# Values matmuls issued in pairs of steps, with softmax-sum completion and layer 1 output pieces moved later

A Trainium2 kernel in raw Bass, reviewed for correctness before it was run.

## The reference

~~~python
import numpy as np
import jax
import jax.numpy as jnp
def _softmax(x, axis=-1):
    return jax.nn.softmax(x, axis=axis)
def _gelu(x):
    return jax.nn.gelu(x, approximate=True)
def _silu(x):
    return jax.nn.silu(x)
def _sigmoid(x):
    return jax.nn.sigmoid(x)
def _layernorm(x, axis=-1, eps=1e-05):
    m = jnp.mean(x, axis=axis, keepdims=True)
    v = jnp.var(x, axis=axis, keepdims=True)
    return (x - m) / jnp.sqrt(v + eps)
def _scatter_add(tgt, idx, src, axis=0):
    return tgt.at[idx].add(src)
def _segment_sum(src, seg, n):
    return jax.ops.segment_sum(src, seg, n)
kernel_name = 'mk_conv_seq_d4_conv_nchw512_r2_ae8121'
def setup_inputs(seed: int=0):
    np.random.seed(seed)
    _w = jnp.asarray
    def _rec_inputs():
        import jax
        import jax.numpy as jnp
        _gk = jax.random.key(seed)
        x = -0.0003929 + 0.9999 * jax.random.normal(jax.random.fold_in(_gk, 1), (8, 256, 32, 32), jnp.float32)
        return x
    x = _rec_inputs()
    def _L0_conv_setup():
        import jax, jax.numpy as jnp
        import numpy as np
        NUM_HEADS = 8
        NUM_GROUPS = 32
        EPS = 1e-05
        def group_norm(x, scale, bias):
            B, C, H, W = x.shape
            xr = x.reshape(B, NUM_GROUPS, C // NUM_GROUPS, H, W)
            mean = xr.mean(axis=(2, 3, 4), keepdims=True)
            var = xr.var(axis=(2, 3, 4), keepdims=True)
            xn = ((xr - mean) * jax.lax.rsqrt(var + EPS)).reshape(B, C, H, W)
            return xn * scale[None, :, None, None] + bias[None, :, None, None]
        key = jax.random.key(seed)
        ks = jax.random.split(key, 4)
        B, C, H, W = (8, 256, 32, 32)
        x = jax.random.normal(ks[0], (B, C, H, W), dtype=jnp.float32)
        gn_scale = jnp.ones((C,), dtype=jnp.float32)
        gn_bias = jnp.zeros((C,), dtype=jnp.float32)
        qkv_w = jax.random.normal(ks[1], (3 * C, C), dtype=jnp.float32) * C ** (-0.5)
        qkv_b = jnp.zeros((3 * C,), dtype=jnp.float32)
        proj_w = jax.random.normal(ks[2], (C, C), dtype=jnp.float32) * C ** (-0.5)
        proj_b = jnp.zeros((C,), dtype=jnp.float32)
        return {'x': x, 'gn_scale': gn_scale, 'gn_bias': gn_bias, 'qkv_w': qkv_w, 'qkv_b': qkv_b, 'proj_w': proj_w, 'proj_b': proj_b}
    _L0_conv_all = _L0_conv_setup()
    _L0_conv_in = {k: v for k, v in _L0_conv_all.items() if k in ('gn_scale', 'gn_bias', 'qkv_w', 'qkv_b', 'proj_w', 'proj_b')}
    del _L0_conv_all
    def _L1_conv_setup():
        import jax, jax.numpy as jnp
        import numpy as np
        H_CH = 32
        key = jax.random.key(seed)
        k0, k1, k2, k3 = jax.random.split(key, 4)
        inputs = jax.random.normal(k0, (8, 256, 32, 32), dtype=jnp.float32)
        Wa = jax.random.normal(k1, (192, 256), dtype=jnp.float32) * 0.05
        Wo = jax.random.normal(k2, (256, 128), dtype=jnp.float32) * 0.05
        gamma = jax.random.normal(k3, (1,), dtype=jnp.float32) * 0.1
        return {'inputs': inputs, 'Wa': Wa, 'Wo': Wo, 'gamma': gamma}
    _L1_conv_all = _L1_conv_setup()
    _L1_conv_in = {k: v for k, v in _L1_conv_all.items() if k in ('Wa', 'Wo', 'gamma')}
    del _L1_conv_all
    def _L2_conv_setup():
        import jax, jax.numpy as jnp
        import numpy as np
        GROUPS = 8
        NUM_HEADS = 8
        EPS = 1e-05
        def _group_norm(x, weight, bias):
            B, C, H, W = x.shape
            xg = x.reshape(B, GROUPS, C // GROUPS, H, W)
            mean = jnp.mean(xg, axis=(2, 3, 4), keepdims=True)
            var = jnp.var(xg, axis=(2, 3, 4), keepdims=True)
            xg = (xg - mean) * jax.lax.rsqrt(var + EPS)
            xn = xg.reshape(B, C, H, W)
            return xn * weight[None, :, None, None] + bias[None, :, None, None]
        key = jax.random.key(seed)
        ks = jax.random.split(key, 5)
        B, C, H, W = (8, 256, 32, 32)
        x = jax.random.normal(ks[0], (B, C, H, W), dtype=jnp.float32)
        gn_weight = jnp.ones((C,), dtype=jnp.float32)
        gn_bias = jnp.zeros((C,), dtype=jnp.float32)
        qkv_weight = jax.random.normal(ks[1], (3 * C, C), dtype=jnp.float32) * (1.0 / np.sqrt(C))
        qkv_bias = jax.random.normal(ks[2], (3 * C,), dtype=jnp.float32) * 0.02
        proj_weight = jax.random.normal(ks[3], (C, C), dtype=jnp.float32) * (1.0 / np.sqrt(C))
        proj_bias = jax.random.normal(ks[4], (C,), dtype=jnp.float32) * 0.02
        return {'x': x, 'gn_weight': gn_weight, 'gn_bias': gn_bias, 'qkv_weight': qkv_weight, 'qkv_bias': qkv_bias, 'proj_weight': proj_weight, 'proj_bias': proj_bias}
    _L2_conv_all = _L2_conv_setup()
    _L2_conv_in = {k: v for k, v in _L2_conv_all.items() if k in ('gn_weight', 'gn_bias', 'qkv_weight', 'qkv_bias', 'proj_weight', 'proj_bias')}
    del _L2_conv_all
    def _L3_conv_setup():
        import jax, jax.numpy as jnp
        import numpy as np
        GROUPS = 8
        HEADS = 8
        EPS = 1e-05
        def group_norm(x, gamma, beta):
            b, c, h, w = x.shape
            xg = x.reshape(b, GROUPS, c // GROUPS, h, w)
            mu = xg.mean(axis=(2, 3, 4), keepdims=True)
            var = xg.var(axis=(2, 3, 4), keepdims=True)
            xn = (xg - mu) / jnp.sqrt(var + EPS)
            xn = xn.reshape(b, c, h, w)
            return xn * gamma[None, :, None, None] + beta[None, :, None, None]
        key = jax.random.key(seed)
        ks = jax.random.split(key, 3)
        b, c, h, w = (8, 256, 32, 32)
        x = jax.random.normal(ks[0], (b, c, h, w), dtype=jnp.float32)
        gamma = jnp.ones((c,), dtype=jnp.float32)
        beta = jnp.zeros((c,), dtype=jnp.float32)
        w_qkv = jax.random.normal(ks[1], (3 * c, c), dtype=jnp.float32) * c ** (-0.5)
        w_out = jax.random.normal(ks[2], (c, c), dtype=jnp.float32) * c ** (-0.5)
        b_out = jnp.zeros((c,), dtype=jnp.float32)
        return {'x': x, 'gamma': gamma, 'beta': beta, 'w_qkv': w_qkv, 'w_out': w_out, 'b_out': b_out}
    _L3_conv_all = _L3_conv_setup()
    _L3_conv_in = {k: v for k, v in _L3_conv_all.items() if k in ('gamma', 'beta', 'w_qkv', 'w_out', 'b_out')}
    del _L3_conv_all
    return {'x': x, 'L0_conv_gn_scale': _L0_conv_in['gn_scale'], 'L0_conv_gn_bias': _L0_conv_in['gn_bias'], 'L0_conv_qkv_w': _L0_conv_in['qkv_w'], 'L0_conv_qkv_b': _L0_conv_in['qkv_b'], 'L0_conv_proj_w': _L0_conv_in['proj_w'], 'L0_conv_proj_b': _L0_conv_in['proj_b'], 'L1_conv_Wa': _L1_conv_in['Wa'], 'L1_conv_Wo': _L1_conv_in['Wo'], 'L1_conv_gamma': _L1_conv_in['gamma'], 'L2_conv_gn_weight': _L2_conv_in['gn_weight'], 'L2_conv_gn_bias': _L2_conv_in['gn_bias'], 'L2_conv_qkv_weight': _L2_conv_in['qkv_weight'], 'L2_conv_qkv_bias': _L2_conv_in['qkv_bias'], 'L2_conv_proj_weight': _L2_conv_in['proj_weight'], 'L2_conv_proj_bias': _L2_conv_in['proj_bias'], 'L3_conv_gamma': _L3_conv_in['gamma'], 'L3_conv_beta': _L3_conv_in['beta'], 'L3_conv_w_qkv': _L3_conv_in['w_qkv'], 'L3_conv_w_out': _L3_conv_in['w_out'], 'L3_conv_b_out': _L3_conv_in['b_out']}
def reference(x, L0_conv_gn_scale, L0_conv_gn_bias, L0_conv_qkv_w, L0_conv_qkv_b, L0_conv_proj_w, L0_conv_proj_b, L1_conv_Wa, L1_conv_Wo, L1_conv_gamma, L2_conv_gn_weight, L2_conv_gn_bias, L2_conv_qkv_weight, L2_conv_qkv_bias, L2_conv_proj_weight, L2_conv_proj_bias, L3_conv_gamma, L3_conv_beta, L3_conv_w_qkv, L3_conv_w_out, L3_conv_b_out):
    import jax
    import jax.numpy as jnp
    def _L0_conv_ref(x, gn_scale, gn_bias, qkv_w, qkv_b, proj_w, proj_b):
        import jax, jax.numpy as jnp
        import numpy as np
        NUM_HEADS = 8
        NUM_GROUPS = 32
        EPS = 1e-05
        def group_norm(x, scale, bias):
            B, C, H, W = x.shape
            xr = x.reshape(B, NUM_GROUPS, C // NUM_GROUPS, H, W)
            mean = xr.mean(axis=(2, 3, 4), keepdims=True)
            var = xr.var(axis=(2, 3, 4), keepdims=True)
            xn = ((xr - mean) * jax.lax.rsqrt(var + EPS)).reshape(B, C, H, W)
            return xn * scale[None, :, None, None] + bias[None, :, None, None]
        B, C, H, W = x.shape
        N = H * W
        dh = C // NUM_HEADS
        h = group_norm(x, gn_scale, gn_bias)
        qkv = jnp.einsum('bchw,oc->bohw', h, qkv_w) + qkv_b[None, :, None, None]
        qkv = qkv.reshape(B, 3, C, N)
        q = qkv[:, 0].reshape(B, NUM_HEADS, dh, N)
        k = qkv[:, 1].reshape(B, NUM_HEADS, dh, N)
        v = qkv[:, 2].reshape(B, NUM_HEADS, dh, N)
        attn = jnp.einsum('bhcn,bhdn->bhcd', q, k) * dh ** (-0.5)
        attn = jax.nn.softmax(attn, axis=-1)
        out = jnp.einsum('bhcd,bhdn->bhcn', attn, v).reshape(B, C, H, W)
        out = jnp.einsum('bchw,oc->bohw', out, proj_w) + proj_b[None, :, None, None]
        return x + out
    def _L1_conv_ref(inputs, Wa, Wo, gamma):
        import jax, jax.numpy as jnp
        import numpy as np
        H_CH = 32
        bs, c, height, width = inputs.shape
        hc = H_CH
        w = jnp.einsum('oi,bihw->bohw', Wa, inputs)
        query = w[:, :hc].reshape(bs, hc, height * width)
        key_ = w[:, hc:2 * hc].reshape(bs, hc, -1)
        value = w[:, 2 * hc:].reshape(bs, c // 2, -1)
        s = jnp.einsum('bcn,bcm->bnm', query, key_)
        attn = jax.nn.softmax(s, axis=2)
        y = jnp.einsum('bcm,bnm->bcn', value, attn)
        y = y.reshape(bs, c // 2, height, width)
        o = jnp.einsum('oi,bihw->bohw', Wo, y) * gamma[0] + inputs
        return o
    def _L2_conv_ref(x, gn_weight, gn_bias, qkv_weight, qkv_bias, proj_weight, proj_bias):
        import jax, jax.numpy as jnp
        import numpy as np
        GROUPS = 8
        NUM_HEADS = 8
        EPS = 1e-05
        def _group_norm(x, weight, bias):
            B, C, H, W = x.shape
            xg = x.reshape(B, GROUPS, C // GROUPS, H, W)
            mean = jnp.mean(xg, axis=(2, 3, 4), keepdims=True)
            var = jnp.var(xg, axis=(2, 3, 4), keepdims=True)
            xg = (xg - mean) * jax.lax.rsqrt(var + EPS)
            xn = xg.reshape(B, C, H, W)
            return xn * weight[None, :, None, None] + bias[None, :, None, None]
        B, C, H, W = x.shape
        hd = C // NUM_HEADS
        h = _group_norm(x, gn_weight, gn_bias)
        qkv = jnp.einsum('bchw,oc->bohw', h, qkv_weight) + qkv_bias[None, :, None, None]
        qkv = qkv.reshape(B, 3, NUM_HEADS, hd, H * W)
        q, k, v = (qkv[:, 0], qkv[:, 1], qkv[:, 2])
        attn = jnp.einsum('bncd,bncf->bndf', q, k) * hd ** (-0.5)
        attn = jax.nn.softmax(attn, axis=-1)
        out = jnp.einsum('bndf,bncf->bncd', attn, v)
        out = out.reshape(B, C, H, W)
        proj = jnp.einsum('bchw,oc->bohw', out, proj_weight) + proj_bias[None, :, None, None]
        return x + proj
    def _L3_conv_ref(x, gamma, beta, w_qkv, w_out, b_out):
        import jax, jax.numpy as jnp
        import numpy as np
        GROUPS = 8
        HEADS = 8
        EPS = 1e-05
        def group_norm(x, gamma, beta):
            b, c, h, w = x.shape
            xg = x.reshape(b, GROUPS, c // GROUPS, h, w)
            mu = xg.mean(axis=(2, 3, 4), keepdims=True)
            var = xg.var(axis=(2, 3, 4), keepdims=True)
            xn = (xg - mu) / jnp.sqrt(var + EPS)
            xn = xn.reshape(b, c, h, w)
            return xn * gamma[None, :, None, None] + beta[None, :, None, None]
        b, c, h, w = x.shape
        n = h * w
        dim_head = c // HEADS
        scale = dim_head ** (-0.5)
        xn = group_norm(x, gamma, beta)
        xf = xn.reshape(b, c, n)
        qkv = jnp.einsum('oc,bcn->bon', w_qkv, xf)
        q, k, v = jnp.split(qkv, 3, axis=1)
        q = q.reshape(b, HEADS, dim_head, n) * scale
        k = k.reshape(b, HEADS, dim_head, n)
        v = v.reshape(b, HEADS, dim_head, n)
        sim = jnp.einsum('bhdi,bhdj->bhij', q, k)
        attn = jax.nn.softmax(sim, axis=-1)
        out = jnp.einsum('bhij,bhdj->bhid', attn, v)
        out = out.transpose(0, 1, 3, 2).reshape(b, c, n)
        out = jnp.einsum('oc,bcn->bon', w_out, out) + b_out[None, :, None]
        return out.reshape(b, c, h, w) + xn
    def _gn(v, G=32, eps=1e-05):
        B_, C_, H_, W_ = v.shape
        g = v.reshape(B_, G, C_ // G, H_, W_)
        m = jnp.mean(g, axis=(2, 3, 4), keepdims=True)
        s = jnp.var(g, axis=(2, 3, 4), keepdims=True)
        return ((g - m) / jnp.sqrt(s + eps)).reshape(v.shape)
    def _ln_c(v, eps=1e-06):
        m = jnp.mean(v, axis=1, keepdims=True)
        s = jnp.var(v, axis=1, keepdims=True)
        return (v - m) / jnp.sqrt(s + eps)
    def _ln_t(v, eps=1e-05):
        m = jnp.mean(v, axis=-1, keepdims=True)
        s = jnp.var(v, axis=-1, keepdims=True)
        return (v - m) / jnp.sqrt(s + eps)
    def _to_tokens(v):
        B_, C_, H_, W_ = v.shape
        return v.reshape(B_, C_, H_ * W_).transpose(0, 2, 1)
    def _from_tokens(t, like):
        B_, C_, H_, W_ = like.shape
        return t.transpose(0, 2, 1).reshape(B_, C_, H_, W_)
    x = _L0_conv_ref(x, L0_conv_gn_scale, L0_conv_gn_bias, L0_conv_qkv_w, L0_conv_qkv_b, L0_conv_proj_w, L0_conv_proj_b)
    x = _L1_conv_ref(x, L1_conv_Wa, L1_conv_Wo, L1_conv_gamma)
    x = _L2_conv_ref(x, L2_conv_gn_weight, L2_conv_gn_bias, L2_conv_qkv_weight, L2_conv_qkv_bias, L2_conv_proj_weight, L2_conv_proj_bias)
    x = _L3_conv_ref(x, L3_conv_gamma, L3_conv_beta, L3_conv_w_qkv, L3_conv_w_out, L3_conv_b_out)
    return x
_drawn_inputs = setup_inputs
def setup_inputs(seed=0):
    import zlib
    import numpy as np
    out = dict(_drawn_inputs(seed))
    spreads = {'L0_conv_gn_scale': (1.0, 0.2),
     'L0_conv_gn_bias': (0.0, 0.1),
     'L0_conv_qkv_b': (0.0, 0.1),
     'L0_conv_proj_b': (0.0, 0.1),
     'L2_conv_gn_weight': (1.0, 0.2),
     'L2_conv_gn_bias': (0.0, 0.1),
     'L3_conv_gamma': (1.0, 0.2),
     'L3_conv_beta': (0.0, 0.1),
     'L3_conv_b_out': (0.0, 0.1)}
    factors = {'L2_conv_qkv_bias': 2.689, 'L2_conv_proj_bias': 2.932}
    for name, (base, spread) in spreads.items():
        noise = np.random.default_rng([zlib.crc32(name.encode()), seed]).standard_normal(out[name].shape)
        drawn = base * np.exp(spread * noise) if base else spread * noise
        out[name] = jnp.asarray(drawn.astype(out[name].dtype))
    for name, factor in factors.items():
        out[name] = (out[name] * factor).astype(out[name].dtype)
    return out
~~~

## The kernel before

This version passed the check below.

Parts that the change does not touch are left out, as marked.

~~~python
from contextlib import ExitStack
import concourse.bass as bass
from concourse import mybir
F32 = mybir.dt.float32
F32R = mybir.dt.float32r
BF16 = mybir.dt.bfloat16
ALU = mybir.AluOpType
ACT = mybir.ActivationFunctionType
AX_X = mybir.AxisListType.X
P = 128
B = 8
C = 256
N = 1024
T = C // P
HEADS = 8
DH = C // HEADS
HPT = P // DH
QW = 512
NQ = N // QW
KC = N // P
QT = QW // P
HC1 = 32
VC1 = C // 2
EPS = 1e-5
SCALE = float(DH) ** -0.5
SPLIT = 3 * DH
MAXROW = SPLIT
ROWS = MAXROW + 2 * HPT
SCORE_BANKS = 2
MAX_BANKS = 3
SIDE_BANKS = 2
PROB_SLOTS = 4
POOLED = 8
STEPS = {1: KC // HPT, 2: KC, 3: KC}
MAXIMA = {1: QT * NQ, 2: HPT * QT * NQ, 3: HPT * QT * NQ}
LAG = HPT
FINISH_AFTER = 4
INVERT_AFTER = 6
SCALE_AFTER = 9
SCALED = 16
LAST_PIECE = 30
COLS = {name: T * i for i, name in enumerate(
    ["gn0_scale", "gn0_bias", "bv0", "proj0_b", "gn2_scale", "gn2_bias", "bq2", "bk2", "bv2", "proj2_b",
     "gn3_scale", "gn3_bias", "proj3_b", "gamma1"])}
IDENT, MEAN8, MEAN32, ZERO = 0, P, 2 * P, 3 * P
CONST_COLS = 3 * P + T
def normalise(layer):
    return ([("stats", layer, t, i) for t in range(T) for i in range(NQ)]
            + [("norm", layer), ("side", layer, "mean"), ("power", layer)]
            + [("apply", layer, t, i) for t in range(T) for i in range(NQ)])
def split_operand(layer, m):
    return [x for i in range(NQ) for x in (("side", layer, "qk", m, i), ("stack", layer, m, i))]
def side(layer, what, n):
    return [("side", layer, what, i) for i in range(n)]
def channel_attention(first):
    if first:
        return (normalise(0) + side(0, "rows", 2) + side(0, "turn", KC // 2))
    return ([("side", 0, "gram"), ("side", 0, "keys"), [("side", 0, "logits"), ("softmax0",)]]
            + [("side", 0, x) for x in ("attv", "attb", "projb", "mix")] + side(0, "out", T * NQ))
def before_layer1():
    return split_operand(1, 0) + side(1, "v", 2)
def after_layer1(rest=True):
    more = split_operand(2, 0) + split_operand(2, 1) + side(2, "v", KC // 2)
    return side(1, "out", T * NQ) + [("save",)] + normalise(2) + (more if rest else [])
def chunks(piece):
    if piece[0] != "side":
        return 1
    return {"qk": T, "v": T, "out": 1 if piece[1] == 1 else T, "gram": KC, "keys": T, "mix": T}.get(piece[2], 1)
def cut(pieces):
    return [x for piece in pieces for x in [("begin", c) + piece[1:] for c in range(chunks(piece) - 1)] + [piece]]
def spread(first, last, pieces):
    pieces = cut(pieces)
    return [(first + (last - first) * (2 * i + 1) // (2 * len(pieces)), x) for i, x in enumerate(pieces)]
def group_sequence():
    end = LAST_PIECE
    out2, out3 = side(2, "out", T * NQ), side(3, "out", T * NQ) + [("store",)]
    out1 = after_layer1(False)
    early2, late2 = (split_operand(2, m) + split_operand(2, m + 1) for m in (0, 2))
    early3, late3 = (split_operand(3, m) + split_operand(3, m + 1) for m in (0, 2))
    rest0 = channel_attention(False)
    gram_to_logits, from_attv = rest0[:3], rest0[3:]
    def at(slots, pieces):
        return [*zip(slots, pieces)]
    def gap(pieces):
        return (None, None, pieces, [])
    def rows(layer, g, slot):
        return (layer, g, None, None, slot, slot)
    def layer2(prior, following):
        a, b, c = [], [], []
        if following:
            a += [(0, ("load",))] + at((10, 12, 14, 16, 17, 20, 23), normalise(0))
            b += at((0, 1, 2, 3), normalise(0)[-T * NQ:])
            b += spread(12, end, side(0, "rows", 2) + side(0, "turn", KC // 2) + gram_to_logits)
            c += from_attv + split_operand(1, 0)
        if prior:
            a += at((1, 2, 3, 4, 5, 8, 11, 15, 16, 17, 18), normalise(3))
            a += at((22, 23, 26, 27), cut([early3[0], early3[2]]))
            b += at((0, 1), (early3[1], early3[3])) + spread(4, 13, early3[4:])
            c += side(3, "v", KC // 2)
        a.append((21, ("reload",)))
        if following:
            c += side(1, "v", 2)
        after23 = [(3, 0, 8, 32, 0, 23), rows(3, 0, 27), (3, 1, 0, 8, 24, 31)] if prior else []
        return [(2, 1, a, [(2, 2, 8, 32, 0, 23), rows(2, 2, 27), (2, 3, 0, 8, 24, 31)]),
                (2, 2, b, [(2, 3, 8, 32, 0, 23), rows(2, 3, 27)] + ([(3, 0, 0, 8, 24, 31)] if prior else [])),
                (2, 3, spread(0, end, c), after23)]
    def layer2_begins(pieces):
        return (2, 0, pieces, [(2, 1, 0, 32, 0, 23), rows(2, 1, 27), (2, 2, 0, 8, 24, 31)])
    layer1 = [(1, 0, [], [(1, 1, 0, 8, 0, 3), rows(1, 1, 6)]), (1, 1, [], [])]
    first = ([gap([("load",)] + channel_attention(True) + rest0 + split_operand(1, 0) + side(1, "v", 2))] + layer1
             + [gap(after_layer1())] + [layer2_begins(spread(0, 20, late2))])
    second = (layer2(False, True) + [gap(out2)] + layer1 + [gap(after_layer1())]
              + [layer2_begins(spread(0, 20, late2))])
    steady = (layer2(True, True)
              + [(3, 0, spread(0, 14, late3) + spread(SCALED, end, out2),
                  [(3, 1, 8, 16, 0, 7), (1, 0, 0, 8, 8, 15), rows(1, 0, 19), (1, 1, 0, 8, 16, 23), rows(1, 1, 27),
                   (3, 1, 16, 24, 24, 31)]),
                 (1, 0, [], [(3, 1, 24, 32, 0, 7)]),
                 (1, 1, [], [rows(3, 1, 3), (3, 2, 0, 8, 0, 7)]),
                 (3, 1, at((12, 13, 14, 15, 16), out1[:T * NQ + 1])
                  + at((17, 17, 18, 18, 19, 21, 24, 28, 29, 30, 31), out1[T * NQ + 1:]),
                  [(3, 2, 8, 32, 0, 23), rows(3, 2, 27), (3, 3, 0, 8, 24, 31)]),
                 (3, 2, spread(0, 20, early2), [(3, 3, 8, 32, 0, 23), rows(3, 3, 27), (2, 0, 0, 8, 24, 31)]),
                 (3, 3, spread(0, end, side(2, "v", KC // 2)),
                  [(2, 0, 8, 32, 0, 23), rows(2, 0, 27), (2, 1, 0, 8, 24, 31)]),
                 (2, 0, spread(0, 14, late2) + spread(SCALED, end, out3),
                  [(2, 1, 8, 32, 0, 23), rows(2, 1, 27), (2, 2, 0, 8, 24, 31)])])
    end3 = [(3, 2, [], [(3, 3, 8, 32, 0, 23), rows(3, 3, 27)]), (3, 3, [], []), gap(out3)]
    last2 = (layer2(True, False)
             + [(3, 0, spread(0, 14, late3) + spread(SCALED, end, out2),
                 [(3, 1, 8, 32, 0, 23), rows(3, 1, 27), (3, 2, 0, 8, 24, 31)]),
                (3, 1, [], [(3, 2, 8, 32, 0, 23), rows(3, 2, 27), (3, 3, 0, 8, 24, 31)])] + end3)
    last3 = ([gap(normalise(3) + early3 + side(3, "v", KC // 2)),
              (3, 0, spread(0, 20, late3), [(3, 1, 0, 32, 0, 23), rows(3, 1, 27), (3, 2, 0, 8, 24, 31)]),
              (3, 1, [], [(3, 2, 8, 32, 0, 23), rows(3, 2, 27), (3, 3, 0, 8, 24, 31)])] + end3)
    return [first, second, steady, last2, last3]
RUNS = [1, 1, B - 2, 1, 1]
STEADY = 2
def flat(pieces):
    return [x for piece in pieces for x in (piece if isinstance(piece, list) else [piece])]
def plans():
    out, late, pending = [], [], []
    clock = 0
    def close(plan, pieces):
        while [x[0] for x in plan if x[0] in ("begin", "side")][-1:] == ["begin"]:
            plan += flat([pieces.pop(0)[1]])
    def advance(plan):
        x = late.pop(0)
        plan.append(x)
        if x[0] == "values" and x[3] == STEPS[x[1]] - 1:
            plan.append(("evacuate",) + x[1:3])
            pending.extend((clock + after, (kind,) + x[1:3]) for kind, after in
                           (("finish", FINISH_AFTER), ("invert", INVERT_AFTER), ("scale", SCALE_AFTER)))
    turns = group_sequence()
    for groups in turns:
        plan = []
        for at, (layer, g, pieces, maxima) in enumerate(groups):
            if layer is None:
                while late:
                    advance(plan)
                plan += [x for _, x in pending] + flat(cut(pieces))
                pending.clear()
                if at + 1 < len(groups):
                    to = groups[at + 1][:2]
                    plan += [("max",) + to + (a,) for a in range(MAXIMA[to[0]])] + [("split",) + to, ("maxrow",) + to]
                continue
            slots = STEPS[layer] * HPT
            pieces = sorted(pieces, key=lambda x: x[0])
            for slot in range(slots):
                s, j = slot // HPT, slot % HPT
                plan.append(("score", layer, g, s, j))
                late.append(("values", layer, g, s) if j == HPT - 1 else ("value", layer, g, s, j))
                turning = []
                for to_layer, to_g, start, stop, low, high in maxima:
                    if start is None:
                        if slot == low:
                            turning.append(("maxrow", to_layer, to_g))
                    elif low <= slot <= high:
                        of, n = high - low + 1, stop - start
                        plan += [("max", to_layer, to_g, start + a)
                                 for a in range(n * (slot - low) // of, n * (slot - low + 1) // of)]
                        if slot == high and stop == MAXIMA[to_layer]:
                            plan.append(("split", to_layer, to_g))
                while pending and pending[0][0] <= clock:
                    x = pending.pop(0)[1]
                    (turning if x[0] == "finish" else plan).append(x)
                while pieces and (pieces[0][0] <= slot or slot == slots - 1):
                    plan += flat([pieces.pop(0)[1]])
                if turning:
                    close(plan, pieces)
                    plan += turning
                while j == HPT - 1 and len(late) > LAG:
                    advance(plan)
                clock += 1
        events = [x for x in plan if x[0] in ("begin", "side")]
        assert all(("side",) + x[2:] in (y, ("side",) + y[2:]) for x, y in zip(events, events[1:]) if x[0] == "begin")
        out.append(plan)
    assert not late and not pending
    return out
class Events:
    def __init__(self, all_plans, events_of, weight=lambda e: 1):
        self.rank, self.events, self.weight = [], [], weight
        for plan in all_plans:
            events = [x for e in plan for x in events_of(e)]
            self.events.append(events)
            rank, n = {}, 0
            for e in events:
                n += weight(e)
                rank[e] = n
            self.rank.append(rank)
        self.total = [sum(weight(e) for e in events) for events in self.events]
        self.start = [sum(self.total[j] * RUNS[j] for j in range(i)) for i in range(len(all_plans))]
        self.ahead = 0 if self.start[STEADY] else 1
    def number(self, turn, e):
        return self.start[turn.n] + self.events[turn.n].index(e)
    def events_before(self, turn, here):
        return sum(turn.place[e] < turn.place[here] for e in self.events[turn.n])
    def slot(self, turn, e):
        assert self.total[STEADY] % PROB_SLOTS == 0
        return self.number(turn, e) % PROB_SLOTS
class Turn:
    def __init__(self, eng, all_plans, n, used=()):
        self.eng, self.n, self.plan = eng, n, all_plans[n]
        self.place = {}
        for i, e in enumerate(self.plan):
            self.place[e] = i
        self.base, self.used = {}, set()
        if n == STEADY:
            name = eng.engine.name
            self.values = [eng.alloc_register(f"awaited{i}_{name}") for i in range(2)]
            for i, events in enumerate(used):
                self.base[events] = eng.alloc_register(f"before{i}_{name}")
                eng.reg_mov(self.base[events], events.start[n] + events.ahead)
    def value(self, events, more):
        if self.n != STEADY:
            return events.start[self.n] + events.ahead + more
        self.used.add(events)
        assert events in self.base, events.events[self.n][:3]
        if more == 0:
            return self.base[events]
        self.values.reverse()
        self.eng.reg_add(self.values[0], self.base[events], more)
        return self.values[0]
    def before(self, events):
        return self.value(events, 0)
    def after(self, events, e, less=0):
        return self.value(events, events.rank[self.n][e] - less)
    def until(self, events, here):
        n = sum(events.weight(e) for e in events.events[self.n] if self.place[e] < self.place[here])
        return self.value(events, n)
    def last(self, events, any_of, here, at=None):
        ranks = [events.rank[self.n][e] for e in any_of
                 if e in events.rank[self.n] and self.place[at or e] < self.place[here]]
        if ranks:
            return self.value(events, max(ranks))
        prior = [self.n - 1] + ([self.n] if self.n == STEADY else [])
        back = [events.total[i] - events.rank[i][e] for i in prior for e in any_of
                if i >= 0 and e in events.rank[i]]
        return self.value(events, -min(back)) if back else None
    def steps_back(self, starts, start, n):
        i = starts.events[self.n].index(start) - n
        if i >= 0:
            return starts.events[self.n][i]
        prior = [self.n - 1] + ([self.n] if self.n == STEADY else [])
        found = {starts.events[k][i] for k in prior if k >= 0}
        assert len(found) <= 1
        return found.pop() if found else None
    def end(self):
        assert self.used == set(self.base), [x.events[self.n][:2] for x in set(self.base) - self.used]
        for events, register in self.base.items():
            self.eng.reg_add(register, register, events.total[self.n])
def build(nc, x, wqk0T, wv0, wp0T, rows0, waT1, woT1, wqkv2T, wp2T, wqkv3T, wp3T, cols, consts, scratch, out):
    PLANS = plans()
    def when(test, weight=lambda e: 1):
        return Events(PLANS, lambda e: [e] if test(e) else [], weight)
    LOADS_X = when(lambda e: e[0] == "load", lambda e: 16)
    SAVES = when(lambda e: e[0] == "save", lambda e: 16)
    RELOADS = when(lambda e: e[0] == "reload", lambda e: 16)
    STORES = when(lambda e: e[0] == "store", lambda e: 16)
    SIDE = when(lambda e: e[0] in ("side", "maxrow", "finish"))
    assert SIDE.total[STEADY] % SIDE_BANKS == 0
    def bank_of(n, e):
        return (SIDE.start[n] + SIDE.rank[n][e] - 1) % SIDE_BANKS
    class SideEvents(Events):
        def __init__(self, bank):
            by_turn = [[e for e in SIDE.events[n] if bank_of(n, e) == bank] for n in range(len(PLANS))]
            super().__init__(by_turn, lambda e: [e])
    SIDES = [SideEvents(bank) for bank in range(SIDE_BANKS)]
    MAXES = when(lambda e: e[0] == "max")
    SCORES = when(lambda e: e[0] == "score")
    VALUES = when(lambda e: e[0] == "values")
    GROUPS = when(lambda e: e[0] == "finish")
    EVACUATED = when(lambda e: e[0] == "evacuate")
    SCALES = when(lambda e: e[0] == "scale")
    INVERTS = when(lambda e: e[0] == "invert")
    SPLITS = when(lambda e: e[0] == "split")
    ROWS_PLACED = when(lambda e: e[0] == "maxrow", lambda e: 16)
    NORMS = when(lambda e: e[0] == "norm")
    SOFTMAX0 = when(lambda e: e[0] == "softmax0")
    PIECES = when(lambda e: e[0] == "side" and e[2] == "qk")
    STEP_STARTS = when(lambda e: e[0] == "score" and e[4] == 0)
    def adds(e):
        if e[0] != "values":
            return []
        _, layer, g, s = e
        tiles = range(HPT * s, HPT * (s + 1)) if layer == 1 else [s]
        return [("add", layer, g, a) for a in tiles if a and (layer == 1 or a < POOLED)]
    ADDS = Events(PLANS, adds)
    STACKED = [Events(PLANS, lambda e, s=s: [e] if e[0] == "stack" and e[-1] % 2 == s else [],
                      lambda e: 16 * (7 if e[1] == 1 else 3)) for s in range(2)]
    OWN = {"stats": 1, "norm": 1, "softmax0": 4, "split": 3, "invert": 1}
    def own_steps(e):
        if e[0] == "side":
            return 2 if e[2] == "mean" else 0
        return OWN.get(e[0], 0)
    VSTEPS = when(own_steps, own_steps)
    PSTEPS = when(lambda e: e[0] == "power", lambda e: 6 if e[1] == 0 else 3)
    ctx = ExitStack()
    with ctx:
        def sb(name, shape, dt=F32):
            return ctx.enter_context(nc.sbuf_tensor(name, shape, dt))
        def sem(name):
            return ctx.enter_context(nc.semaphore(name))
        wqk0_sb = sb("wqk0_sb", [P, T, 2 * C])
        wv0_sb = sb("wv0_sb", [P, T, C])
        wp_sb = {0: sb("wp0_sb", [P, T, C]), 2: sb("wp2_sb", [P, T, C]), 3: sb("wp3_sb", [P, T, C])}
        wa1_sb = sb("wa1_sb", [P, T, 2 * HC1 + VC1])
        wo1_sb = sb("wo1_sb", [P, C])
        wqkv_sb = {2: sb("wqkv2_sb", [P, T, 3 * C]), 3: sb("wqkv3_sb", [P, T, 3 * C])}
        rows0_sb = sb("rows0_sb", [1, 2 * C])
        cols_sb = sb("cols_sb", [P, len(COLS) * T])
        const_sb = sb("const_sb", [P, CONST_COLS])
        ident_bf = sb("ident_bf", [P, P], BF16)
        ones = sb("ones", [P, DH])
        half_power = sb("half_power", [P, T])
        n_power = sb("n_power", [P, T])
        count_n = sb("count_n", [1, 1])
        projb2 = sb("projb2", [P, T])
        xa = sb("xa", [P, T, N])
        xb = sb("xb", [P, T, N])
        at_ha = nc.sbuf_base
        ha = sb("ha", [P, T, N])
        qk1 = nc.alloc_sbuf_tensor_at("qk1", [P, T, N], F32R, offset=at_ha)
        hb = sb("hb", [P, T, N])
        images = {0: xa, 2: xa, 3: xb}
        normed = {0: ha, 2: ha, 3: hb}
        att = sb("att", [P, T, N])
        att1 = att[:, 1, :]
        vT2 = sb("vT2", [P, KC, C])
        vT3 = sb("vT3", [P, KC, C])
        hT = vT3
        stats = sb("stats", [P, T, NQ, 6])
        mv = sb("mv", [P, T, 2])
        gm = sb("gm", [P, T, 2])
        gvar = sb("gvar", [P, T])
        rstd = sb("rstd", [P, T])
        ga = sb("ga", [P, T])
        gb = sb("gb", [P, T])
        small = sb("small", [P, T])
        shift = sb("shift", [P, T])
        hsum = sb("hsum", [P, T])
        su_rows = att[0:1, 1, 0:2 * C]
        products0 = sb("products0", [P, 2, T, C])
        gram, gk = products0[:, 0], products0[:, 1]
        vT1 = products0[:, :, :, :].rearrange("p a t c -> p (a t c)").rearrange("p (k c) -> p k c", c=VC1)
        vT = {1: vT1, 2: vT2, 3: vT3}
        attv, mixT = gram, gk
        l0, l0T = (att[:, 1, a:a + T * DH].rearrange("p (t d) -> p t d", t=T) for a in (QW, QW + T * DH))
        l0max = sb("l0max", [P, T])
        l0sum = sb("l0sum", [P, T])
        attb = sb("attb", [P, T])
        projb0 = sb("projb0", [P, T])
        hi = [sb(f"hi{s}", [P, QW], F32R) for s in range(2)]
        lo = [sb(f"lo{s}", [P, QW], F32R) for s in range(2)]
        Q = sb("Q", [P, HEADS, N], F32R)
        K = sb("K", [P, HEADS, N], F32R)
        Q1, K1 = qk1[:, 0, :], qk1[:, 1, :]
        maxpart = {layer: sb(f"maxpart{layer}", [P, QT * HPT, NQ]) for layer in (1, 2)}
        maxpart[3] = maxpart[2]
        maxima = sb("maxima", [P, QT * HPT, 2])
        maxsplit = sb("maxsplit", [P, QT * HPT, 2], BF16)
        prob = [sb(f"prob{i}", [P, HPT, QW]) for i in range(PROB_SLOTS)]
        acc = sb("acc", [P, HPT, QW])
        max_rows = sb("max_rows", [P, QW], F32R)
        turned_sums = sb("turned_sums", [P, QW // DH, DH])
        inverse = sb("inverse", [P, QW // DH])
        psum = ctx.enter_context(nc.psum_tensor("psum", [P, 8, QW], F32))
        score_bank = [psum[:, i, :] for i in range(SCORE_BANKS)]
        max_bank = [psum[:, SCORE_BANKS + i, :] for i in range(MAX_BANKS)]
        values_bank = psum[:, 5, :]
        side_banks = [psum[:, 6 + i, :] for i in range(SIDE_BANKS)]
        loaded = sem("loaded")
# ... lines 393 to 425 left out
        NEEDS = {("side", 0, "gram"): ("side", 0, "turn", KC // 2 - 1), ("side", 0, "keys"): ("side", 0, "gram"),
# ... lines 427 to 430 left out
        SEMAPHORES = [
# ... lines 432 to 444 left out
        LOADS = [(wqk0_sb, wqk0T), (wv0_sb, wv0), (wp_sb[0], wp0T), (wa1_sb, waT1), (wqkv_sb[2], wqkv2T),
                 (wp_sb[2], wp2T), (wqkv_sb[3], wqkv3T), (wp_sb[3], wp3T)]
        N_LOADS = len(LOADS) + 4
# ... lines 448 to 455 left out
        def last_bank(b, e, here):
            at = [b.n] if e in b.place and b.place[e] < b.place[here] else [b.n - 1] + ([b.n] if b.n == STEADY else [])
            banks = {bank_of(n, e) for n in at}
            assert len(banks) == 1, (b.n, e)
            return banks.pop()
        def filled_last(b, e, here):
# ... lines 462 to 468 left out
        def run(eng, program, used):
            for n in range(len(PLANS)):
                b = Turn(eng, PLANS, n, used)
                if n == STEADY:
# ... lines 473 to 601 left out
        def _(act):
            act.wait_ge(loaded, 16 * N_LOADS)
            act.activation(ident_bf[:, :], const_sb[:, IDENT:IDENT + P], ACT.Identity).then_inc(set_up, 1)
            def program(b, number):
                for e in b.plan:
# ... lines 607 to 609 left out
                    if e[0] == "apply":
                        _, layer, t, i = e
                        first, part = (t, i) == (0, 0), slice(i * QW, (i + 1) * QW)
                        if layer == 3 and first:
                            left = b.last(STORES, [("store",)], e)
                            if left is not None:
# ... lines 616 to 622 left out
                    elif e[0] == "side":
                        layer, what = e[1], e[2]
                        if layer == 0 and what in ("rows", "turn", "gram", "keys", "attv", "mix"):
                            act.wait_ge(*filled(b, e))
                            if what == "rows":
# ... lines 628 to 671 left out
                    elif e[0] == "score":
                        _, layer, g, s, j = e
                        start = ("score", layer, g, s, 0)
                        if j == 0:
# ... lines 676 to 680 left out
                            if old is not None:
                                _, old_layer, old_g, old_s, _ = old
                                a = HPT * old_s + HPT - 1 if old_layer == 1 else max(1, old_s)
                                if old_layer == 1 or old_s < POOLED:
                                    at = ("values", old_layer, old_g, old_s if old_layer == 1 else a)
                                    act.wait_ge(added, b.last(ADDS, [("add", old_layer, old_g, a)], e, at))
                        act.wait_ge(score_full, b.after(SCORES, e))
                        act.activation(prob[STEP_STARTS.slot(b, start)][:, j, :],
# ... lines 689 to 692 left out
        def _(dve):
# ... lines 694 to 700 left out
            def program(b, number):
                for e in b.plan:
# ... lines 703 to 710 left out
                    if e[0] == "stats":
                        _, layer, t, i = e
                        if layer == 0 and (t, i) == (0, 0):
                            dve.wait_ge(x_loaded, b.after(LOADS_X, ("load",)))
                        dve.bn_stats(stats[:, t, i, :], images[layer][:, t, i * QW:(i + 1) * QW]).then_inc(vstep, 1)
# ... lines 716 to 740 left out
                    elif e[0] == "side":
# ... lines 742 to 770 left out
                        elif what == "out":
                            i = e[3]
                            t, part = i // NQ, slice((i % NQ) * QW, (i % NQ + 1) * QW)
                            if layer == 0 and i == 0:
                                dve.wait_ge(*taken(b, ("side", 0, "projb")))
                            if layer == 2 and i == 0:
                                dve.wait_ge(reloaded, b.after(RELOADS, ("reload",)))
                            dve.wait_ge(*filled(b, e))
# ... lines 779 to 828 left out
        def _(pe):
# ... lines 830 to 839 left out
            def program(b, number):
                for e in b.plan:
                    if e[0] == "begin":
                        chunk, piece = e[1], ("side",) + e[2:]
                    else:
                        chunk, piece = chunks(e) - 1, e
                    if e[0] == "values" and e[1] != 1 and e[3] == KC - 1 and POOLED < KC:
                        piece = ("finish",) + e[1:3]
                    if piece in SIDE.rank[b.n]:
                        bank = bank_of(b.n, piece)
                        side_bank, side_full = side_banks[bank], side_fulls[bank]
                    if piece in SIDE.rank[b.n] and chunk == 0 and (e[0] != "finish" or e[1] == 1 or POOLED == KC):
                        pe.wait_ge(side_frees[bank], b.after(SIDES[bank], piece, 1))
                    if piece in NEEDS and chunk == 0:
                        pe.wait_ge(*taken(b, NEEDS[piece]))
                    if piece[0] == "side":
                        layer, what = piece[1], piece[2]
                        def share(parts):
                            parts = list(parts)
                            n = chunks(piece)
                            return parts[chunk * len(parts) // n:(chunk + 1) * len(parts) // n]
                        if what == "mean":
                            pe.wait_ge(moments_ready, b.after(NORMS, ("norm", layer)))
# ... lines 863 to 932 left out
                        elif what == "qk":
# ... lines 934 to 939 left out
                            else:
                                if m == 0 and i == 0 and chunk == 0:
                                    pe.wait_ge(h_ready, b.after(NORMS, ("norm", layer)))
                                o = (m % 2) * C + (m // 2) * P
# ... lines 944 to 955 left out
                        elif what == "out":
                            i = piece[3]
                            ot, part = i // NQ, slice((i % NQ) * QW, (i % NQ + 1) * QW)
                            if layer != 0 and i == 0 and chunk == 0:
                                g = NQ - 1 if layer == 1 else T * NQ - 1
                                pe.wait_ge(group_done, b.last(SCALES, [("scale", layer, g)], e))
# ... lines 962 to 971 left out
                    elif e[0] == "max":
# ... lines 973 to 978 left out
                        half = slice((a % NQ) * QW, (a % NQ + 1) * QW)
                        if a == 0 and (layer == 1 and g == 0 or layer != 1 and g % NQ == 0):
                            ms = [0] if layer == 1 else [g // NQ * 2, g // NQ * 2 + 1]
                            for i in range(2):
# ... lines 983 to 1002 left out
                    elif e[0] == "score":
# ... lines 1004 to 1007 left out
                        elif SCORES.start[b.n]:
                            pe.wait_ge(exp_done, b.before(SCORES))
                        if s == 0 and j == 0:
                            pe.wait_ge(rows_placed, b.last(ROWS_PLACED, [("maxrow", layer, g)], e))
                        if layer == 1:
# ... lines 1013 to 1020 left out
                    elif e[0] in ("value", "values"):
                        layer, g, s = e[1:4]
                        j = e[4] if e[0] == "value" else HPT - 1
                        slot = prob[VALUES.slot(b, ("values", layer, g, s))]
                        if s == 0 and j == 0 and EVACUATED.start[b.n] + EVACUATED.events_before(b, e):
                            pe.wait_ge(evacuated, b.until(EVACUATED, e))
                        if s == 0 and j == 0:
                            values = ("side", layer, "v", 1 if layer == 1 else KC // 2 - 1)
                            if values in SIDE.rank[b.n] and b.place[values] < b.place[e]:
                                pe.wait_ge(*taken(b, values))
                        pe.wait_ge(exp_done, b.last(SCORES, [("score", layer, g, s, j)], e))
# ... lines 1032 to 1040 left out
                        if e[0] == "values":
                            if layer != 1 and s == KC - 1 and POOLED < KC:
                                for own in range(POOLED, KC):
                                    tiles = prob[VALUES.slot(b, ("values", layer, g, own))]
# ... lines 1045 to 1050 left out
                    elif e[0] == "finish":
                        _, layer, g = e
                        add = ("add", layer, g, (KC if layer == 1 else POOLED) - 1)
                        at = ("values", layer, g, STEPS[1] - 1 if layer == 1 else POOLED - 1)
                        pe.wait_ge(added, b.last(ADDS, [add], e, at))
                        for j in range(HPT):
                            ins = pe.matmul(side_bank[head_rows(j), :], ones[:, :], acc[:, 0 if layer == 1 else j, :],
# ... lines 1058 to 1060 left out
def kernel(**inputs):
# ... lines 1062 to 1076 left out
    for i in range(P):
        consts[i, IDENT + i] = 1.0
        for at, width in ((MEAN8, C // 32), (MEAN32, C // 8)):
            consts[i, at + i // width * width:at + (i // width + 1) * width] = 1.0 / width
    arrays = {
        "x": a["x"].reshape(B, C, N),
# ... lines 1083 to 1091 left out
    args = {k: nc.dram_tensor(f"in_{k}", v.shape, F32, kind="ExternalInput").ap() for k, v in arrays.items()}
    scratch = nc.dram_tensor("scratch", (B, C, N), F32, kind="Internal").ap()
    out = nc.dram_tensor("out_0", (B, C, N), F32, kind="ExternalOutput").ap()
# ... lines 1095 to 1098 left out
~~~

## The change

The tensor engine now issues the probability-times-value matmuls for two steps at a time, after every even score step, so that it alternates less often between scores and values. Each group's denominator matmul, inversion and scaling move four slots later, to 8, 10 and 13 slots after the group's last values step. The layer 1 output pieces, the second normalisation and the pieces that wait for scaled attention move later to match. The four probability buffers and the single accumulator are kept.

~~~diff
--- before.py
+++ after.py
@@ -33,12 +33,12 @@
 POOLED = 8
 STEPS = {1: KC // HPT, 2: KC, 3: KC}
 MAXIMA = {1: QT * NQ, 2: HPT * QT * NQ, 3: HPT * QT * NQ}
 LAG = HPT
-FINISH_AFTER = 4
-INVERT_AFTER = 6
-SCALE_AFTER = 9
-SCALED = 16
+FINISH_AFTER = 8
+INVERT_AFTER = 10
+SCALE_AFTER = 13
+SCALED = 19
 LAST_PIECE = 30
 COLS = {name: T * i for i, name in enumerate(
     ["gn0_scale", "gn0_bias", "bv0", "proj0_b", "gn2_scale", "gn2_bias", "bq2", "bk2", "bv2", "proj2_b",
      "gn3_scale", "gn3_bias", "proj3_b", "gamma1"])}
@@ -116,10 +116,10 @@
                   [(3, 1, 8, 16, 0, 7), (1, 0, 0, 8, 8, 15), rows(1, 0, 19), (1, 1, 0, 8, 16, 23), rows(1, 1, 27),
                    (3, 1, 16, 24, 24, 31)]),
                  (1, 0, [], [(3, 1, 24, 32, 0, 7)]),
                  (1, 1, [], [rows(3, 1, 3), (3, 2, 0, 8, 0, 7)]),
-                 (3, 1, at((12, 13, 14, 15, 16), out1[:T * NQ + 1])
-                  + at((17, 17, 18, 18, 19, 21, 24, 28, 29, 30, 31), out1[T * NQ + 1:]),
+                 (3, 1, at((16, 17, 18, 19, 20), out1[:T * NQ + 1])
+                  + at((20, 20, 21, 21, 22, 24, 27, 29, 30, 31, 31), out1[T * NQ + 1:]),
                   [(3, 2, 8, 32, 0, 23), rows(3, 2, 27), (3, 3, 0, 8, 24, 31)]),
                  (3, 2, spread(0, 20, early2), [(3, 3, 8, 32, 0, 23), rows(3, 3, 27), (2, 0, 0, 8, 24, 31)]),
                  (3, 3, spread(0, end, side(2, "v", KC // 2)),
                   [(2, 0, 8, 32, 0, 23), rows(2, 0, 27), (2, 1, 0, 8, 24, 31)]),
@@ -188,9 +188,9 @@
                     plan += flat([pieces.pop(0)[1]])
                 if turning:
                     close(plan, pieces)
                     plan += turning
-                while j == HPT - 1 and len(late) > LAG:
+                while s % 2 == 0 and j == HPT - 1 and len(late) > LAG:
                     advance(plan)
                 clock += 1
         events = [x for x in plan if x[0] in ("begin", "side")]
         assert all(("side",) + x[2:] in (y, ("side",) + y[2:]) for x, y in zip(events, events[1:]) if x[0] == "begin")
~~~

## The check

The check is the build for the chip, then a run in the instruction-level simulator with its race detector on. The run must end, and the outputs must be finite and agree with the reference within bounds. The ways it can end:

A. it passes
B. a data race: two accesses to the same memory (SBUF, PSUM or DRAM) that nothing orders, a PSUM bank conflict among them
C. a semaphore race: a wait that different increments can meet, or an increment or clear that is not ordered with a wait and can change what the wait sees
D. deadlock or hang: instructions wait on each other for ever, whether the build finds the cycle, the simulator stops, or the run times out
E. NaN or inf turns up in an output or on the way
F. wrong values: finite, but they differ from the reference by more than the check allows
G. a read of memory that was never written or still holds another tile's data, or an access out of bounds
H. the build refuses the kernel: no space, an operand or instruction that the hardware rules do not allow, or a check of the builder such as low-precision accumulation
I. the chip stops the program with an error

## The review, before the run

**Probability slots.** Groups have 8 or 2 steps, so step parity carries across groups. After an even step s, `late` holds only step s. Scores s+1 and s+2 follow, then values s and s+1. At most three steps are live and `PROB_SLOTS = 4`. The exp of step n needs values and adds of step n-4, which the plan places earlier, including add 1 for an old step 0. Safe, and there is no PE/ACT cycle.

**Turn boundaries.** `second` and `steady` both end in (2,0) with steps 6 and 7 in `late` and `pending` empty. The back counts in `last` therefore agree on every trip. Value and score step numbers still match modulo 4. Safe.

**Values bank.** Evacuation still lands at slot 3 of the next group, and the next group's first value waits on `evacuated`. Safe.

**Side banks.** `finish` falls at slot 11 and `invert` at slot 13, ahead of that slot's pieces. At most one side piece (slot 12) lies between them, so the bank is not asked for again before the DVE reaches `invert`. At (1,1) slot 3, `maxrow` of (3,1) and `finish` of (3,0) take different banks. Safe.

**Scaled outputs.** Scale lands at slot 16. It is appended before that slot's pieces, so `out1` at 16 and `out2`/`out3` from `SCALED = 19` come after it. The two zips have 5 and 11 entries. `out2` ends by slot 29, before the next evacuation into `att`. Safe.

**Inverse buffer.** Every invert/scale pair completes before the next invert in the plan. Safe.

**Accumulator `acc`, the only copy.** The first add of a group overwrites `acc`, so the previous group's `finish` must have read it.
- Long groups: `finish` is due at slot 11. `plan += turning` comes before the `advance` that issues values 0 and 1 in the same slot. Correct, with no slack.
- Steady, (3,0)→(1,0)→(1,1)→(3,1): the `finish` of (3,0) and that of (1,0) each fall exactly at slot 3 of a later group, and that of (1,1) at slot 11 of (3,1), all ahead of `advance`. Correct.
- `first` and `second`, where layer 1 is followed by a gap: this is different.

Working `first` with clock 0 at (1,0) slot 0:
- (1,0) advances nothing. At step 0 `len(late)` is 4, and step 1 is odd.
- (1,1) slot 3, clock 11, issues values (1,0,0) and (1,0,1) and `evacuate`. `finish` (1,0) is due at 11+8 = 19.
- (1,1) ends at clock 15 with eight entries of (1,1) in `late`.
- The gap first runs `while late: advance(plan)`, and only then `plan += [x for _, x in pending]`.

The plan therefore reads values (1,1,0), values (1,1,1), `evacuate` (1,1), then `finish` (1,0). Both groups use `acc[:, 0]`. Adds for (1,1) hang on its values events, so they precede the `finish` that must read the sums of (1,0). Before the change, `finish` (1,0) was due at clock 15 and was placed ahead of values (1,1,0).

On the PE side, `finish` waits for `added` to reach add 7 of (1,0). That is a lower bound and does not hold back add 1 of (1,1). On the adding side, the wait is in code not shown. `GROUPS` counts finishes, and the visible pattern is `events_before` with `until`, as for `evacuated`. A wait of that form counts only finishes placed earlier in the plan. In `first` that is zero, so no wait is emitted. The accumulator write and the PE read of `acc` would then be unordered. A wait naming the previous group's finish would still be safe and would not deadlock, since values (1,1) do not need the adds.

**Numerics and build.** No shape, dtype or allocation changes. Begin/side adjacency is kept by `close`.

Least trust: `acc` between layer 1's two groups when a gap follows. The race detector should report it before the outputs are compared.

A 14%, B 69%, C 2%, D 4%, E 1%, F 8%, G 1%, H 1%, I 0%.

Forecast: B.

## The result

The version failed with a data race.

~~~text
RaceCondition: Single-core race (core 0)
WRITE(acc) without proper synchronization with prior op WRITE(acc) which is Pool instruction #36, but this WRITE is only synchronized with Pool instructions through #35.
Prior Instruction I-584 :  PL TensorTensor wait:S[added]>=6 out=[dt.float32@acc_set:[[2048, 128], [1, 512]]] in=[dt.float32@acc_set:[[2048, 128], [1, 512]], dt.float32@prob1_set+1536:[[2048, 128], [1, 512]]] op=AluOpType.add  update:S[added]++1
Current Instruction I-586 :  PL TensorTensor wait:S[exp_done]>=10 out=[dt.float32@acc_set:[[2048, 128], [1, 512]]] in=[dt.float32@prob2_set:[[2048, 128], [1, 512]], dt.float32@prob2_set+512:[[2048, 128], [1, 512]]] op=AluOpType.add  update:S[added]++1
~~~

## The repair

A later version passed the same check. Against the failing version:

~~~diff
--- before.py
+++ after.py
@@ -151,18 +151,21 @@
             plan.append(("evacuate",) + x[1:3])
             pending.extend((clock + after, (kind,) + x[1:3]) for kind, after in
                            (("finish", FINISH_AFTER), ("invert", INVERT_AFTER), ("scale", SCALE_AFTER)))
     turns = group_sequence()
     for groups in turns:
         plan = []
         for at, (layer, g, pieces, maxima) in enumerate(groups):
             if layer is None:
                 while late:
+                    if late[0][0] == "value" and late[0][3:] == (0, 0):
+                        plan += [x for _, x in pending]
+                        pending.clear()
                     advance(plan)
                 plan += [x for _, x in pending] + flat(cut(pieces))
                 pending.clear()
                 if at + 1 < len(groups):
                     to = groups[at + 1][:2]
                     plan += [("max",) + to + (a,) for a in range(MAXIMA[to[0]])] + [("split",) + to, ("maxrow",) + to]
                 continue
             slots = STEPS[layer] * HPT
             pieces = sorted(pieces, key=lambda x: x[0])
~~~

## Why

The failing pair is in turn `first`, between layer 1's two groups. I-584 adds `prob1_set+1536` into `acc`, which is probability slot 1, j = 3. That is tile 7, the last add of group (1,0): six adds precede it, which fits its `added>=6`. I-586 writes `prob2_set` plus `prob2_set+512` into the same columns of `acc`. That is the first add of group (1,1). Its `exp_done>=10` is the eight scores of (1,0) plus two.

Both groups use `acc[:, 0]`. What should separate them, as far as the printed code shows, is `finish` of (1,0), the PE matmul that reads `acc` after it has waited on `added` for tile 7.

The plan order, counted with clock 0 at (1,0) slot 0:
- (1,0) advances nothing. After step 0, `len(late) > LAG` is 4 > 4, and step 1 is odd under `s % 2 == 0`.
- At (1,1) slot 3, clock 11, `late` holds 12 entries and eight are advanced. The last is values (1,0,1), so `evacuate` follows and `finish` becomes due at 11 + 8 = 19.
- (1,1) ends after clock 15 with its eight entries still in `late`.
- The gap runs `while late:` first, and only afterwards `plan += [x for _, x in pending]`.

So both `values` events of (1,1), and the adds derived from them, stand ahead of `finish` (1,0). At the first add of (1,1), a wait that counts earlier finishes in the plan finds none. The tool's text agrees: the write is ordered only through Pool #35, which fits the add whose increment I-584 waited for. `finish` (1,0) itself waits for the increment of #36. Had I-586 been ordered after that `finish`, it would have been ordered after #36 as well. The message therefore also shows that the write is not ordered behind the PE's read of `acc`.

`FINISH_AFTER = 8` is the decisive line. In the earlier passing version, `finish` was due at 11 + 4 = 15. It was placed at (1,1) slot 7 through `turning`, ahead of that slot's `advance`. With 8 it misses the group whether or not steps are paired. With pairing and 4 it would still fall at slot 7. These two mixed cases are plan arithmetic, not run. The moves of `SCALED`, of the `out1` slots and of the invert and scale delays play no part in this pair.

The repair tests inside the drain loop whether the next entry is value (0, 0) of a group, by `late[0][3:] == (0, 0)`. If so, it flushes `pending` before `advance`. In the gap after layer 1 this puts `finish` (1,0) ahead of all values and adds of (1,1). The Pool's wait then has a finish to count, and through it the add is ordered after both #36 and the PE's read.

This is a cure, not a silencing, because the read now comes before the overwrite in the plan. The same flush also moves `invert` and `scale` of (1,0). The passing version had them after the drain, so their move is not what removes this race. Gaps after eight-step groups start their drain at step 6, so the test does not fire there.

The Pool program and its waits are among the lines left out, so the exact form of the missing wait is inferred from the message and the repair. The output names one race and shows nothing of turn `second`, which has the same layout.

## On a chip

Very likely yes: in PE order `finish` of (1,0) comes after the values of (1,1), while the wait printed on the Pool add is for exponentials and the message shows it is not ordered behind that `finish`, so `acc` can be overwritten before the sums of (1,0) are read, giving finite but wrong softmax denominators. This rests on the code's plan order and the tool message. The reported write–write pair alone may do no harm, since the Trainium skill's "GPSIMD Engine Reference" says each core takes its own partitions of every instruction and starts the next when its share is done.

## The review in hindsight

The review forecast B and named the place. The deciding step was to work the gap through in numbers: `finish` (1,0) "due at 11+8 = 19", (1,1) ending at clock 15, and the gap draining `late` before `pending`. It then asked what a wait counting earlier finishes would do and found "In `first` that is zero, so no wait is emitted."

It left open whether the unseen Pool wait had that form, which was fair given the lines left out.

It expected the accumulator write and the PE read of `acc` to be the unordered pair. The detector named the Pool's own two writes instead, the last add of (1,0) and the first of (1,1). Both follow from the same missing wait, because the wait on `finish` was also what carried the order from one group's adds to the next. The review did not mention that second role. It also did not say that the longer finish delay alone already produces the bad order.

## What to carry to other kernels

When events in a generated schedule are delayed, recheck every place where the schedule drains early: a delay that fits inside long groups can outlast a short group followed by a flush. Where waits are derived by counting earlier events in the plan, a misplaced event can lower the count that the wait asks for, or remove the wait. For a single accumulator reused by consecutive groups, confirm in each sequence of groups that the consumer of the old contents stands before the first write of the new ones, and that the write waits for it. The consumer's wait may also be the only thing ordering the producer engine's own writes.
